# A change to a kernel

A Trainium2 kernel in raw Bass. Each change is traced through the code before it is run; then its result is given, and at the end why.

## The inputs

From the reference program:

~~~python
kernel_name = 'mk_dlrm_tower_d1_rec_r8_c60c62'
~~~

The reference program's inputs, by name, type and shape:

~~~text
r_dense_features: float32 [512, 128]
ids: int32 [512, 26]
tbl_0: float32 [1250, 128]
tbl_1: float32 [1250, 128]
tbl_2: float32 [1000, 128]
tbl_3: float32 [1000, 128]
tbl_4: float32 [1250, 128]
tbl_5: float32 [12500, 128]
tbl_6: float32 [1250, 128]
tbl_7: float32 [1000, 128]
tbl_8: float32 [1250, 128]
tbl_9: float32 [12500, 128]
tbl_10: float32 [1250, 128]
tbl_11: float32 [1000, 128]
tbl_12: float32 [1250, 128]
tbl_13: float32 [12500, 128]
tbl_14: float32 [1000, 128]
tbl_15: float32 [12500, 128]
tbl_16: float32 [12500, 128]
tbl_17: float32 [125000, 128]
tbl_18: float32 [12500, 128]
tbl_19: float32 [1250, 128]
tbl_20: float32 [12500, 128]
tbl_21: float32 [1250, 128]
tbl_22: float32 [1250, 128]
tbl_23: float32 [1250, 128]
tbl_24: float32 [1000, 128]
tbl_25: float32 [1000, 128]
W_top1: float32 [607, 512]
b_top1: float32 [512]
W_top2: float32 [512, 256]
b_top2: float32 [256]
W_top3: float32 [256, 1]
~~~

## The kernel

This version passes the check below.

~~~python
def dlrm_tower(nc, r_dense_features, ids, ids_cols, tables, W_top1, b_top1, W_top2, b_top2, W_top3, out):
    import concourse.bass as bass
    from concourse import mybir
    from contextlib import ExitStack
    fp32 = mybir.dt.float32
    i32 = mybir.dt.int32
    fp16 = mybir.dt.float16
    bf16 = mybir.dt.bfloat16
    fp32r = mybir.dt.float32r
    ALU = mybir.AluOpType
    ACT = mybir.ActivationFunctionType
    P = 128
    B, F = ids.shape
    D = tables[0].shape[1]
    H1, H2 = W_top2.shape
    NT = B // P
    QUAD = 32
    SPG = P // QUAD
    NV = F + 1
    DENSE = F
    GPT = P // SPG
    GPB = 8
    NG = GPT // GPB
    NC = F // SPG
    NK = NC * SPG
    NX = F - NK
    assert NX == 2
    N1 = H1 // P
    N2 = H2 // P
    REPEATS = {DENSE: NV, F - 1: NV + 1}
    PAD = NV + NX
    M = QUAD * (SPG - 1) + PAD
    ONE = QUAD * (SPG - 1) + NV
    HOT = [25, 24, 14, 11, 7, 3]
    HC = 8
    HP = tables[HOT[0]].shape[0] // HC
    assert all(tables[f].shape[0] == HP * HC <= 2048 for f in HOT) and HP <= P
    HS = HP // 16 * 16
    HA = 1
    HV = HC - HA
    LATE_FROM = 1
    LATE = [2]
    HOT = HOT + LATE
    LOADS = 3
    WARM = 10
    NH = len(HOT)
    NF = NH - len(LATE)
    COLD = [f for f in range(F) if f not in HOT or f in LATE]
    SLOTS = [[21, 22, 23, DENSE], [17, 18, 19, 20], [12, 13, 15, 16], [8, 9, 10], [4, 5, 6], [1, 2], [0]]
    NQ = len(SLOTS)
    AFTER = [[], [0], [1], [2, 3], [4, 5], [6]]
    assert len(AFTER) == NF and sum(AFTER, []) == list(range(NQ))
    assert sorted(sum(SLOTS, [f for f in HOT if f not in LATE])) == list(range(NV))
    def slots_of(t, q):
        return [slot for slot in SLOTS[q] if t < LATE_FROM or slot not in LATE]
    def looked_up(k):
        return slice(LATE_FROM * P if HOT[k] in LATE else 0, B)
    def runs(t, q):
        found = []
        for at, slot in enumerate(slots_of(t, q)):
            if found and found[-1][1] + found[-1][2] == slot:
                found[-1][2] += 1
            else:
                found.append([at, slot, 1])
        return found
    with ExitStack() as ctx:
        def sb(name, shape, dt=fp32):
            return ctx.enter_context(nc.sbuf_tensor(name, shape, dt))
        def ps(name, shape):
            return ctx.enter_context(nc.psum_tensor(name, shape, fp32))
        def sem(name):
            return ctx.enter_context(nc.semaphore(name))
        ids_sb = sb("ids_sb", [P, NT, F], i32)
        dense = sb("dense", [P, NT, D])
        emb = sb("emb", [P, 2, len(COLD), D])
        vecT = sb("vecT", [P, B, QUAD])
        pairs = sb("pairs", [P, NC, B])
        w1_pair = sb("w1_pair", [P, NC, H1])
        w1_dense = sb("w1_dense", [P, 2, H1])
        w1_sum = sb("w1_sum", [P, H1])
        w2 = sb("w2", [P, N1, H2])
        w3 = sb("w3", [P, N2])
        b2 = sb("b2", [P, N2])
        h1T = sb("h1T", [P, N1, B])
        h2T = sb("h2T", [P, N2, B])
        y = sb("y", [1, P, NT])
        ones_row = sb("ones_row", [1, B])
        ident = sb("ident", [P, P])
        row_int = sb("row_int", [HP, 1], i32)
        row_of = sb("row_of", [HP, 1])
        hot_ids = sb("hot_ids", [P, LOADS, B], i32)
        hot_rel = sb("hot_rel", [HP, 2, B], fp16)
        hot_far = sb("hot_far", [HP, B], bf16)
        one_hot = sb("one_hot", [HP, 2, HC, B], fp32r)
        hot_tab = sb("hot_tab", [HP, LOADS, HC, D])
        hot_part = sb("hot_part", [HP, 2, 2, HC, D], fp32r)
        filling = sb("filling", [P, 2 + HA])
        tp = [ps(f"tp{i}", [P, 4, P]) for i in range(2)]
        gram = [ps(f"gram{i}", [P, GPB, P]) for i in range(2)]
        mlp = [ps(f"mlp{i}", [P, 4, P]) for i in range(2)]
        ids_in = sem("ids_in")
        dense_in = sem("dense_in")
        gathered = [[sem(f"gathered{t}_{q}") for q in range(NQ)] for t in range(NT)]
        hot_ids_in = [sem(f"hot_ids_in{k}") for k in range(NH)]
        hot_tab_in = [sem(f"hot_tab_in{k}") for k in range(NH)]
        rows_int = sem("rows_int")
        rows_set = sem("rows_set")
        rel_set = sem("rel_set")
        one_hot_dve = sem("one_hot_dve")
        far_set = sem("far_set")
        one_hot_act = sem("one_hot_act")
        high_set = sem("high_set")
        first_high_set = sem("first_high_set")
        filling_set = sem("filling_set")
        low_set = sem("low_set")
        hot_done = sem("hot_done")
        hot_set = sem("hot_set")
        w1_in = sem("w1_in")
        wd_in = sem("wd_in")
        w23_in = sem("w23_in")
        w1_zero = sem("w1_zero")
        gaps_in = sem("gaps_in")
        ones_set = sem("ones_set")
        pads_set = sem("pads_set")
        ident_zero = sem("ident_zero")
        ident_set = sem("ident_set")
        wsum_set = sem("wsum_set")
        transposed = sem("transposed")
        vec_set = sem("vec_set")
        gram_done = sem("gram_done")
        extra_act = sem("extra_act")
        extra_dve = sem("extra_dve")
        pairs_act = sem("pairs_act")
        pairs_dve = sem("pairs_dve")
        mlp1_done = sem("mlp1_done")
        h1_act = sem("h1_act")
        h1_dve = sem("h1_dve")
        mlp2_done = sem("mlp2_done")
        h2_set = sem("h2_set")
        mlp3_done = sem("mlp3_done")
        y_set = sem("y_set")
        y_out = sem("y_out")
        block = ctx.enter_context(nc.Block())
        @block.sync
        def _(sp):
            sp.dma_start(ids_sb[:], ids.rearrange("(p t) f -> p t f", t=NT)).then_inc(ids_in, 16)
            def load_hot(k):
                table = tables[HOT[k]].rearrange("(p c) d -> p c d", c=HC)
                if k >= LOADS:
                    sp.wait_ge(rel_set, k - LOADS + 1)
                col = ids_cols[HOT[k]:HOT[k] + 1, :]
                sp.dma_start(hot_ids[:, k % LOADS, :], col.to_broadcast([P, B])).then_inc(hot_ids_in[k], 16)
                if k >= LOADS:
                    sp.wait_ge(low_set, k - LOADS + 1)
                sp.dma_start(hot_tab[0:HS, k % LOADS], table[0:HS]).then_inc(hot_tab_in[k], 16)
                sp.dma_start(hot_tab[HS:HP, k % LOADS], table[HS:HP]).then_inc(hot_tab_in[k], 16)
            for k in range(LOADS):
                load_hot(k)
            sp.dma_start(dense[:], r_dense_features.rearrange("(p t) d -> p t d", t=NT)).then_inc(dense_in, 16)
            sp.dma_start(w1_dense[:, 0], W_top1[0:D, :]).then_inc(wd_in, 16)
            sp.dma_start(w1_dense[:, 1], W_top1[W_top1.shape[0] - D:, :]).then_inc(wd_in, 16)
            sp.wait_ge(w1_zero, 1)
            row = D + F
            for i in range(NK):
                if i % 5 == 0 and LOADS + i // 5 < NH:
                    load_hot(LOADS + i // 5)
                j, c = i % SPG, i // SPG
                n = F - 1 - i
                sp.dma_start(w1_pair[QUAD * j + i + 1:QUAD * j + F, c, :], W_top1[row:row + n, :]).then_inc(w1_in, 16)
                row += n
            for j in range(SPG):
                sp.dma_start(w1_pair[QUAD * j + DENSE:QUAD * j + DENSE + 1, :, :],
                             W_top1[D + j:D + NK:SPG, :].rearrange("(o c) n -> o c n", o=1)).then_inc(w1_in, 16)
            sp.dma_start(w1_pair[NV:NV + 1, 0:NX, :],
                         W_top1[D + NK:D + F, :].rearrange("(o c) n -> o c n", o=1)).then_inc(w1_in, 16)
            sp.dma_start(w1_pair[NV + 1:NV + 2, 0, :], W_top1[row:row + 1, :]).then_inc(w1_in, 16)
            sp.dma_start(w1_pair[ONE:ONE + 1, NC - 1, :], b_top1.rearrange("(o n) -> o n", o=1)).then_inc(w1_in, 16)
            for j in range(1, SPG):
                gap = slice(QUAD * j + NV, QUAD * (j + 1))
                chunks = NC - 1 if j == SPG - 1 else NC
                sp.dma_start(pairs[gap, 0:chunks, :], w1_pair[gap, 0:chunks, :]).then_inc(gaps_in, 16)
            sp.dma_start(pairs[NV:QUAD, NX:NC, :], w1_pair[NV:QUAD, NX:NC, :]).then_inc(gaps_in, 16)
            sp.dma_start(pairs[PAD:QUAD, 0:NX, :], w1_pair[PAD:QUAD, 0:NX, :]).then_inc(gaps_in, 16)
            sp.dma_start(pairs[ONE + 1:P, NC - 1, :], w1_pair[ONE + 1:P, NC - 1, :]).then_inc(gaps_in, 16)
            sp.wait_ge(ones_set, 1)
            sp.dma_start(pairs[ONE:ONE + 1, NC - 1, :], ones_row[:]).then_inc(gaps_in, 16)
            sp.dma_start(w2[:], W_top2.rearrange("(k p) n -> p k n", p=P)).then_inc(w23_in, 16)
            with nc.allow_non_contiguous_dma(reason="two short columns"):
                sp.dma_start(w3[:], W_top3.rearrange("(k p) o -> p (k o)", p=P)).then_inc(w23_in, 16)
                sp.dma_start(b2[:], b_top2.rearrange("(k p) -> p k", p=P)).then_inc(w23_in, 16)
            sp.wait_ge(y_set, NT)
            sp.dma_start(out.rearrange("(o b) n -> o (b n)", o=1), y[:].rearrange("o p t -> o (p t)")).then_inc(y_out, 16)
            sp.wait_ge(y_out, 16)
        W1_LOADS = NK + SPG + 3
        GAP_LOADS = SPG + 3
        @block.gpsimd
        def _(pool):
            nc.gpsimd.memset(ident[:], 0.0).then_inc(ident_zero, 1)
            pool.wait_ge(ident_zero, 1)
            nc.gpsimd.affine_select(out=ident[:], in_=ident[:], compare_op=ALU.not_equal, fill=1.0,
                                    base=0, pattern=[[-1, P]], channel_multiplier=1).then_inc(ident_set, 1)
            nc.gpsimd.iota(row_int[:], [[0, 1]], base=0, channel_multiplier=-HC).then_inc(rows_int, 1)
            nc.gpsimd.memset(ones_row[:], 1.0).then_inc(ones_set, 1)
            pool.wait_ge(ids_in, 16)
            for t in range(NT):
                for q in range(NQ):
                    if t >= 2:
                        pool.wait_ge(transposed, (t - 2) * NQ + q + 1)
                    for f in slots_of(t, q):
                        if f == DENSE:
                            continue
                        nc.gpsimd.indirect_dma_start(emb[:, t % 2, COLD.index(f), :], None, tables[f],
                                                     bass.IndirectOffsetOnAxis(ids_sb[:, t, f:f + 1], 0)
                                                     ).then_inc(gathered[t][q], 16)
        def hot_psum(k):
            n = (looked_up(k).stop - looked_up(k).start) // P
            if k >= NF:
                return gram[0][:, 0:n, :]
            return gram[k // 2 % 2][:, 4 * (k % 2):4 * (k % 2) + n, :]
        def h1_psum(half):
            return mlp[half][:, 0:2]
        def h2_psum(t, n):
            return tp[1][:, 0] if t == NT - 1 and n else mlp[0][:, 2 + n]
        y_psum = mlp[1][0:1, 2]
        def block_of(t, g, s, rows, first, n):
            return gram[(t * NG + g) % 2][QUAD * s:QUAD * s + rows, first:first + n, s * F:(s + 1) * F]
        def samples(t, g, s, first, n):
            at = t * P + (g * GPB + first) * SPG + s
            return slice(at, at + SPG * (n - 1) + 1, SPG)
        def copy_extra(copy, t, g, s, first, n):
            return copy(pairs[0:PAD, 0:NX, samples(t, g, s, first, n)].rearrange("p c g -> p g c"),
                        block_of(t, g, s, PAD, first, n)[:, :, NK:F])
        def copy_columns(copy, t, g, s, j, first, n):
            return copy(pairs[QUAD * j:QUAD * j + NV, :, samples(t, g, s, first, n)].rearrange("p c g -> p g c"),
                        block_of(t, g, s, NV, first, n)[:, :, j:NK:SPG])
        def pieces(t, g):
            n = GPB // 2 if (t, g) == (NT - 1, NG - 1) else GPB
            return [(first, n) for first in range(0, GPB, n)]
        @block.scalar
        def _(act):
            def relative(k):
                cols = looked_up(k)
                act.wait_ge(hot_ids_in[k], 16)
                if k >= 2:
                    act.wait_ge(one_hot_dve, HV * (k - 1))
                    act.wait_ge(far_set, HA * (k - 1))
                nc.scalar.activation(hot_rel[:, k % 2, cols], hot_ids[0:HP, k % LOADS, cols], ACT.Identity,
                                     bias=row_of[:]).then_inc(rel_set, 1)
            def split_high(k):
                act.wait_ge(hot_tab_in[k], 32)
                if k >= 2:
                    act.wait_ge(hot_done, k - 1)
                chunks = slice(0, HC)
                if k == 0:
                    nc.scalar.copy(hot_part[:, 0, 0, 0:HC // 2], hot_tab[:, 0, 0:HC // 2]).then_inc(first_high_set, 1)
                    chunks = slice(HC // 2, HC)
                nc.scalar.copy(hot_part[:, k % 2, 0, chunks], hot_tab[:, k % LOADS, chunks]).then_inc(high_set, 1)
            def one_hots(k):
                cols = looked_up(k)
                act.wait_ge(rel_set, k + 1)
                for a in range(HA):
                    done = k * HA + a
                    if done > 0:
                        act.wait_ge(one_hot_act, done)
                    nc.scalar.activation(hot_far[:, cols], hot_rel[:, k % 2, cols], ACT.Square,
                                         bias=filling[0:HP, 2 + a:3 + a]).then_inc(far_set, 1)
                    act.wait_ge(far_set, done + 1)
                    nc.scalar.activation(one_hot[:, k % 2, HV + a, cols], hot_far[:, cols], ACT.Relu,
                                         bias=filling[0:HP, 1:2], scale=-1.0).then_inc(one_hot_act, 1)
            def hot_out(k):
                act.wait_ge(hot_done, k + 1)
                for slot in (HOT[k], REPEATS.get(HOT[k])):
                    if slot is not None:
                        last = nc.scalar.copy(vecT[:, looked_up(k), slot], hot_psum(k).rearrange("d t p -> d (t p)"))
                last.then_inc(hot_set, 1)
            def slots_out(t, q):
                act.wait_ge(transposed, t * NQ + q + 1)
                for at, slot, n in runs(t, q):
                    last = nc.scalar.copy(vecT[:, t * P:(t + 1) * P, slot:slot + n].rearrange("p b s -> p s b"),
                                          tp[(t * NQ + q) % 2][:, at:at + n, :])
                for at, slot in enumerate(slots_of(t, q)):
                    if slot in REPEATS:
                        last = nc.scalar.copy(vecT[:, t * P:(t + 1) * P, REPEATS[slot]],
                                              tp[(t * NQ + q) % 2][:, at, :])
                last.then_inc(vec_set, 1)
            def pairs_out(t, g):
                for piece, (first, n) in enumerate(pieces(t, g)):
                    act.wait_ge(gram_done, t * NG + g + 1 + piece)
                    for s in range(2):
                        copy_extra(nc.scalar.copy, t, g, s, first, n).then_inc(extra_act, 1)
                    for j in range(SPG - 1, -1, -1):
                        if j == 0:
                            act.wait_ge(extra_act, 2 * (t * NG + g + 1 + piece))
                        for s in range(2):
                            last = copy_columns(nc.scalar.copy, t, g, s, j, first, n)
                last.then_inc(pairs_act, 1)
            def h1_out(t):
                act.wait_ge(mlp1_done, 2 * t + 1)
                nc.scalar.activation(h1T[:, 0:2, t * P:(t + 1) * P], h1_psum(0), ACT.Relu).then_inc(h1_act, 1)
            def h2_out(t, k):
                act.wait_ge(mlp2_done, N2 * t + k + 1)
                act.wait_ge(w23_in, 48)
                nc.scalar.activation(h2T[:, k, t * P:(t + 1) * P], h2_psum(t, k), ACT.Relu,
                                     bias=b2[:, k:k + 1]).then_inc(h2_set, 1)
            def looked_out(k):
                hot_out(k)
                for q in AFTER[k]:
                    slots_out(0, q)
            act.wait_ge(filling_set, 2 + HA)
            nc.scalar.copy(vecT[:, :, PAD:QUAD], filling[:, 0:1].to_broadcast([P, B, QUAD - PAD])).then_inc(pads_set, 1)
            act.wait_ge(rows_set, 1)
            relative(0)
            split_high(0)
            for k in range(NF):
                one_hots(k)
                if k + 1 < NH:
                    relative(k + 1)
                    split_high(k + 1)
                if k > 0:
                    looked_out(k - 1)
            looked_out(NF - 1)
            for k in range(NF, NH):
                one_hots(k)
            for t in range(1, NT):
                pairs_out(t - 1, 0)
                slots_out(t, 0)
                pairs_out(t - 1, 1)
                slots_out(t, 1)
                pairs_out(t - 1, 2)
                pairs_out(t - 1, 3)
                if t == 1:
                    for k in range(NF, NH):
                        hot_out(k)
                slots_out(t, 2)
                h1_out(t - 1)
                slots_out(t, 3)
                for q in range(4, NQ):
                    slots_out(t, q)
                for k in range(N2):
                    h2_out(t - 1, k)
            for g in range(NG):
                pairs_out(NT - 1, g)
            h1_out(NT - 1)
            for k in range(N2):
                h2_out(NT - 1, k)
        @block.vector
        def _(dve):
            nc.vector.memset(filling[:, 0:1], 0.0).then_inc(filling_set, 1)
            nc.vector.memset(filling[:, 1:2], 1.0).then_inc(filling_set, 1)
            for a in range(HA):
                nc.vector.memset(filling[:, 2 + a:3 + a], -float(HV + a)).then_inc(filling_set, 1)
            dve.wait_ge(rows_int, 1)
            nc.vector.tensor_copy(row_of[:], row_int[:]).then_inc(rows_set, 1)
            nc.vector.memset(w1_pair[:], 0.0).then_inc(w1_zero, 1)
            def one_hots(k):
                dve.wait_ge(rel_set, k + 1)
                if k >= 2:
                    dve.wait_ge(hot_done, k - 1)
                cols = looked_up(k)
                for c in range(HV):
                    nc.vector.tensor_scalar(one_hot[:, k % 2, c, cols], hot_rel[:, k % 2, cols], float(c), None,
                                            ALU.is_equal).then_inc(one_hot_dve, 1)
            def split_low(k):
                if k == 0:
                    dve.wait_ge(first_high_set, 1)
                dve.wait_ge(high_set, k + 1)
                nc.vector.tensor_tensor(hot_part[:, k % 2, 1], hot_tab[:, k % LOADS], hot_part[:, k % 2, 0],
                                        ALU.subtract).then_inc(low_set, 1)
            for k in range(NH):
                if k == NF:
                    dve.wait_ge(wd_in, 32)
                    nc.vector.tensor_tensor(w1_sum[:], w1_dense[:, 0], w1_dense[:, 1], ALU.add).then_inc(wsum_set, 1)
                one_hots(k)
                split_low(k)
            def pairs_out(t, g):
                for piece, (first, n) in enumerate(pieces(t, g)):
                    dve.wait_ge(gram_done, t * NG + g + 1 + piece)
                    for s in range(2, SPG):
                        copy_extra(nc.vector.tensor_copy, t, g, s, first, n).then_inc(extra_dve, 1)
                    for j in range(SPG - 1, -1, -1):
                        if j == 0:
                            dve.wait_ge(extra_dve, 2 * (t * NG + g + 1 + piece))
                        for s in range(2, SPG):
                            last = copy_columns(nc.vector.tensor_copy, t, g, s, j, first, n)
                last.then_inc(pairs_dve, 1)
            def h1_out(t):
                dve.wait_ge(mlp1_done, 2 * (t + 1))
                nc.vector.tensor_scalar_max(h1T[:, 2:4, t * P:(t + 1) * P], h1_psum(1), 0.0).then_inc(h1_dve, 1)
            def y_out_of(t):
                dve.wait_ge(mlp3_done, t + 1)
                nc.vector.tensor_copy(y[:, :, t], y_psum).then_inc(y_set, 1)
            for t in range(NT):
                for g in range(NG):
                    pairs_out(t, g)
                    if t > 0 and g == 0:
                        y_out_of(t - 1)
                h1_out(t)
            y_out_of(NT - 1)
        @block.tensor
        def _(pe):
            def transposes(t, q):
                k = t * NQ + q
                if k >= 2:
                    pe.wait_ge(vec_set, k - 1)
                pe.wait_ge(gathered[t][q], 16 * sum(slot != DENSE for slot in slots_of(t, q)))
                for at, slot in enumerate(slots_of(t, q)):
                    if slot == DENSE and t == 0:
                        pe.wait_ge(dense_in, 16)
                    src = dense[:, t, :] if slot == DENSE else emb[:, t % 2, COLD.index(slot), :]
                    last = nc.tensor.transpose(tp[k % 2][:, at, :], src, ident[:])
                last.then_inc(transposed, 1)
            def look_up(k):
                if k == 0:
                    pe.wait_ge(first_high_set, 1)
                else:
                    pe.wait_ge(high_set, k + 1)
                if k >= 4:
                    pe.wait_ge(hot_set, k - 3)
                if k >= NF:
                    pe.wait_ge(pairs_act, NG - 1)
                    pe.wait_ge(pairs_dve, NG - 1)
                steps = [(part, c) for part in range(2) for c in range(HC)]
                for part, c in steps:
                    if (k, part, c) == (0, 0, HC // 2):
                        pe.wait_ge(high_set, 1)
                    if part == 0 and c < HV:
                        pe.wait_ge(one_hot_dve, HV * k + c + 1)
                    elif part == 0:
                        pe.wait_ge(one_hot_act, HA * k + c - HV + 1)
                    elif c == 0:
                        pe.wait_ge(low_set, k + 1)
                    last = nc.tensor.matmul(hot_psum(k), hot_part[:, k % 2, part, c, :],
                                            one_hot[:, k % 2, c, looked_up(k)],
                                            start=(part, c) == steps[0], stop=(part, c) == steps[-1])
                last.then_inc(hot_done, 1)
            def grams(t, g):
                k = t * NG + g
                pe.wait_ge(vec_set, NQ * (t + 1))
                if k == 0:
                    pe.wait_ge(hot_set, NF)
                    pe.wait_ge(pads_set, 1)
                elif k == NG * LATE_FROM:
                    pe.wait_ge(hot_set, NH)
                if k >= 2:
                    pe.wait_ge(pairs_act, k - 1)
                    pe.wait_ge(pairs_dve, k - 1)
                for i in range(GPB):
                    b0 = t * P + (g * GPB + i) * SPG
                    last = nc.tensor.matmul(gram[k % 2][0:M, i, 0:SPG * F],
                                            vecT[:, b0:b0 + SPG, :].rearrange("p b s -> p (b s)")[:, 0:M],
                                            vecT[:, b0:b0 + SPG, 0:F], start=True, stop=True)
                    if i + 1 in [first + n for first, n in pieces(t, g)]:
                        last.then_inc(gram_done, 1)
            def layer1_dense(t):
                if t > 0:
                    pe.wait_ge(h2_set, N2 * t)
                    pe.wait_ge(y_set, t)
                else:
                    pe.wait_ge(wsum_set, 1)
                    pe.wait_ge(vec_set, 1)
                for n in range(N1):
                    nc.tensor.matmul(h1_psum(n // 2)[:, n % 2], w1_sum[:, n * P:(n + 1) * P],
                                     vecT[:, t * P:(t + 1) * P, DENSE], start=n % 2 == 0, stop=False,
                                     skip_group_check=True)
            def layer1_pairs(t, half):
                if t == 0:
                    pe.wait_ge(gaps_in, 16 * GAP_LOADS)
                    pe.wait_ge(w1_in, 16 * W1_LOADS)
                pe.wait_ge(pairs_act, NG * (t + 1))
                pe.wait_ge(pairs_dve, NG * (t + 1))
                for n in (2 * half, 2 * half + 1):
                    for c in range(NC):
                        last = nc.tensor.matmul(h1_psum(half)[:, n % 2], w1_pair[:, c, n * P:(n + 1) * P],
                                                pairs[:, c, t * P:(t + 1) * P], start=False, stop=c == NC - 1,
                                                skip_group_check=True)
                last.then_inc(mlp1_done, 1)
            def layer2(t, parts):
                if t == 0:
                    pe.wait_ge(w23_in, 48)
                pe.wait_ge(h1_act, t + 1)
                for half in range(2):
                    if half == 1:
                        pe.wait_ge(h1_dve, t + 1)
                    for n in parts:
                        for k in (2 * half, 2 * half + 1):
                            last = nc.tensor.matmul(h2_psum(t, n), w2[:, k, n * P:(n + 1) * P],
                                                    h1T[:, k, t * P:(t + 1) * P],
                                                    start=k == 0, stop=k == N1 - 1)
                        if half == 1 and t == NT - 1:
                            last.then_inc(mlp2_done, 1)
                if t < NT - 1 and N2 - 1 in parts:
                    last.then_inc(mlp2_done, N2)
            def layer3(t):
                for k in range(N2):
                    pe.wait_ge(h2_set, N2 * t + k + 1)
                    last = nc.tensor.matmul(y_psum, w3[:, k:k + 1], h2T[:, k, t * P:(t + 1) * P],
                                            start=k == 0, stop=k == N2 - 1)
                last.then_inc(mlp3_done, 1)
            pe.wait_ge(ident_set, 1)
            for _ in range(WARM):
                nc.tensor.matmul(mlp[1][:, 0], ident[:], ident[:], start=True, stop=True)
            for k in range(NF):
                look_up(k)
                for q in AFTER[k]:
                    transposes(0, q)
            layer1_dense(0)
            for t in range(1, NT):
                grams(t - 1, 0)
                transposes(t, 0)
                if t > 1:
                    layer3(t - 2)
                grams(t - 1, 1)
                grams(t - 1, 2)
                transposes(t, 1)
                grams(t - 1, 3)
                if t > 1:
                    layer1_dense(t - 1)
                else:
                    for k in range(NF, NH):
                        look_up(k)
                transposes(t, 2)
                layer1_pairs(t - 1, 0)
                transposes(t, 3)
                layer1_pairs(t - 1, 1)
                for q in range(4, NQ - 2):
                    transposes(t, q)
                if t < NT - 1:
                    transposes(t, NQ - 2)
                    layer2(t - 1, (0,))
                    transposes(t, NQ - 1)
                    layer2(t - 1, (1,))
                else:
                    layer2(t - 1, (0,))
                    transposes(t, NQ - 2)
                    layer2(t - 1, (1,))
                    transposes(t, NQ - 1)
            for g in range(NG):
                grams(NT - 1, g)
                if g == 0:
                    layer3(NT - 2)
            layer1_dense(NT - 1)
            layer1_pairs(NT - 1, 0)
            layer1_pairs(NT - 1, 1)
            layer2(NT - 1, (0, 1))
            layer3(NT - 1)
def kernel(**inputs):
    import numpy as np
    import concourse.bacc as bacc
    from concourse import mybir
    from concourse.bass_utils import run_bass_kernel_spmd
    nc = bacc.Bacc("TRN2", target_bir_lowering=False, num_devices=1)
    arrays, aps = {}, {}
    for name, value in inputs.items():
        a = np.ascontiguousarray(value)
        arrays[f"in_{name}"] = a
        aps[name] = nc.dram_tensor(f"in_{name}", a.shape, mybir.dt.from_np(a.dtype), kind="ExternalInput").ap()
    batch, features = inputs["ids"].shape
    cols = np.ascontiguousarray(np.asarray(inputs["ids"]).reshape(128, batch // 128, features)
                                .transpose(2, 1, 0).reshape(features, batch))
    arrays["in_ids_cols"] = cols
    ids_cols = nc.dram_tensor("in_ids_cols", cols.shape, mybir.dt.from_np(cols.dtype), kind="ExternalInput").ap()
    out = nc.dram_tensor("out_y", (batch, 1), mybir.dt.float32, kind="ExternalOutput").ap()
    dlrm_tower(nc, aps["r_dense_features"], aps["ids"], ids_cols, [aps[f"tbl_{f}"] for f in range(features)],
               aps["W_top1"], aps["b_top1"], aps["W_top2"], aps["b_top2"], aps["W_top3"], out)
    return run_bass_kernel_spmd(nc, [arrays], core_ids=[0]).results[0]["out_y"]
~~~

## The check

Each version is built for the chip and then run in the instruction-level simulator with its race detector on. The run must end, and the outputs must be finite and agree with the reference within bounds. A version can fail by a data race, a semaphore race, a deadlock, NaN or inf, wrong values, a read of memory that it has not written, or a refusal by the build. The simulator fills memory that was never written with NaN and refuses most reads of bytes that still belong to an earlier tile.

## Change 1, to the kernel above

~~~diff
--- before.py
+++ after.py
@@ -233,6 +233,8 @@
         def copy_columns(copy, t, g, s, j, first, n):
             return copy(pairs[QUAD * j:QUAD * j + NV, :, samples(t, g, s, first, n)].rearrange("p c g -> p g c"),
                         block_of(t, g, s, NV, first, n)[:, :, j:NK:SPG])
+        def act_samples(t, g, j):
+            return 3 if (t, g) == (NT - 1, NG - 1) and j >= 3 else 2
         def pieces(t, g):
             n = GPB // 2 if (t, g) == (NT - 1, NG - 1) else GPB
             return [(first, n) for first in range(0, GPB, n)]
@@ -291,7 +293,7 @@
                     for j in range(SPG - 1, -1, -1):
                         if j == 0:
                             act.wait_ge(extra_act, 2 * (t * NG + g + 1 + piece))
-                        for s in range(2):
+                        for s in range(act_samples(t, g, j)):
                             last = copy_columns(nc.scalar.copy, t, g, s, j, first, n)
                 last.then_inc(pairs_act, 1)
             def h1_out(t):
@@ -380,7 +382,7 @@
                     for j in range(SPG - 1, -1, -1):
                         if j == 0:
                             dve.wait_ge(extra_dve, 2 * (t * NG + g + 1 + piece))
-                        for s in range(2, SPG):
+                        for s in range(act_samples(t, g, j), SPG):
                             last = copy_columns(nc.vector.tensor_copy, t, g, s, j, first, n)
                 last.then_inc(pairs_dve, 1)
             def h1_out(t):
~~~

### Trace

1. Hunks in order.
 - Hunk 1 adds `act_samples(t, g, j)`: 3 for the last `(t, g)` when `j >= 3`, otherwise 2.
 - Hunk 2 makes ScalarE's column loop run over `range(act_samples(t, g, j))`. It touches reads of `gram` and writes of `pairs`.
 - Hunk 3 makes VectorE's loop start at `act_samples(t, g, j)`. No semaphore, shape or allocation changes.

2. Loop values. F = NK + 2 and SPG = 128/32 = 4. The slot lists cover `range(NV)` with DENSE as the top slot, so F = 26, NC = 6, NK = 24, NV = 27, PAD = 29, GPT = 32 and NG = 4.
 - First trip, (0,0): every j returns 2, so ScalarE takes s = 0,1 and VectorE s = 2,3, as before.
 - A middle trip such as (NT-1, 2) also returns 2.
 - Last trip, (NT-1, 3): j = 3 returns 3, giving ScalarE s = 0,1,2 and VectorE s = 3. For j = 2,1,0 it returns 2. Each (j, s) is copied exactly once, so no column is lost or doubled.

3. Is the moved write ordered against the extras? `copy_extra` for s = 2 is VectorE's and writes `pairs[0:PAD, 0:NX, ...]`, partitions 0 to 28. The moved copy writes `pairs[QUAD * j:QUAD * j + NV, ...]`, partitions 96 to 122. These are disjoint. Only j = 0 overwrites extras, and `act_samples` leaves j = 0 at the old split, so the `extra_act` and `extra_dve` waits still guard the same engines.

4. Does the moved write collide with other writers of `pairs`? VectorE's j = 3, s = 3 copy uses `samples` with step SPG and start offset 3, against offset 2, so different elements. The gap DMAs for j = 3 write partitions 123 to 127, and the ones row is ONE = 123. The moved copy stops at 122. No overlap.

5. Are the source data ready, and do consumers wait? ScalarE executes `act.wait_ge(gram_done, t * NG + g + 1 + piece)` before the copy. In the last trip `pieces` gives (0,4) and (4,4), and PE increments after i = 3 and i = 7, so each half is complete. The moved copy precedes ScalarE's final j = 0 copy, which carries `pairs_act`. The page on PSUM states ScalarE's queue is strict FIFO, and `layer1_pairs` waits for both `pairs_act` and `pairs_dve` at NG * NT. Both counts stay one per (t, g).

6. Is the operand legal? Source `gram[1][64:91, first:first+4, 52:78]`, sliced `[:, :, 3:24:4]`, yields 27 x 4 x 6 fp32. The destination, rearranged, is 27 x 4 x 6. The start partitions are 64 and 96, both quadrant starts. ScalarE reads PSUM and writes SBUF, which it may do.

7. Which PSUM banks and quadrants do the two engines now share? A `gram` buffer is 8 * 128 * 4 = 4096 bytes per partition: two banks, four groups each. A piece with n = 4 is exactly one bank, so PE's writing of piece 1 stays in the other bank. Before the change ScalarE read quadrants 0 and 1, and VectorE 2 and 3. Now ScalarE's fifth instruction in each piece reads quadrant 2 of that bank.

8. What orders that read against VectorE's reads of quadrant 2? Both engines leave on the same `gram_done` value. ScalarE runs extra s=0, extra s=1, then j=3 with s=0,1,2. VectorE runs extra s=2, extra s=3, j=3 s=3, then j=2 s=2, j=2 s=3, j=1 s=2 and so on. Neither engine waits on the other's `extra_*` or `pairs_*` here. ScalarE's quadrant-2 read therefore floats against VectorE's j=2, s=2 read and its neighbours, in the same bank.

9. Are two reads harmless? As a value dependence, yes: neither writes. The Trainium skill's page "PSUM — Partial Sum Buffer" states otherwise for the bank: ScalarE-read with VectorE-read on one bank x quadrant raises `PSUM_COLLISION`, even at disjoint columns, and colliding reads return wrong data. Different quadrants run clean, which was the separation the old split by `s` gave. The short copies may miss each other in simulated time, but nothing enforces that.

10. Weighing. Semaphore counts, coverage, destinations and shapes all hold, so hang, NaN and wrong coverage are unlikely. The one fault is the unordered sharing of bank x quadrant 2 of `gram[1]` in the last group. Doubt remains whether the detector reports read against read. The forecast is a PSUM bank conflict between ScalarE and VectorE.

Verdict before the run: it fails with a data race (chance of passing: 39 in 100).

### Result

The version failed with a data race.

~~~text
PsumBankConflict: PSUM bank conflict (core 0): Activation READ(gram1) and the earlier DVE READ(gram1) both use PSUM bank 4, partitions 64-95, and nothing orders them: the earlier instruction is DVE instruction #224 and engine Activation is only synchronized with DVE instructions through #208.
Prior Instruction I-1074 : DVE TensorCopy out=[dt.float32@pairs_set+98786:[[3072, 27], [4, 4], [512, 6]]] in=[dt.float32@gram1_set+65589:[[1024, 27], [128, 4], [4, 6]]] 
Current Instruction I-761 : ACT TensorCopy out=[dt.float32@pairs_set+295394:[[3072, 27], [4, 4], [512, 6]]] in=[dt.float32@gram1_set+65591:[[1024, 27], [128, 4], [4, 6]]] 
~~~

## Trying a fix

Steps 8 and 9 found this. Activation's 65591 is the moved j=3, s=2 read; DVE's 65589 is j=1, s=2, both in bank 4, partitions 64-95. Activation must start after DVE's extras and finish before DVE's j=2, s=2, in both pieces.

~~~diff
--- before.py
+++ after.py
@@ -131,4 +131,5 @@
         extra_act = sem("extra_act")
         extra_dve = sem("extra_dve")
+        third_read = sem("third_read")
         pairs_act = sem("pairs_act")
         pairs_dve = sem("pairs_dve")
@@ -295,5 +296,9 @@
                             act.wait_ge(extra_act, 2 * (t * NG + g + 1 + piece))
                         for s in range(act_samples(t, g, j)):
+                            if s == 2:
+                                act.wait_ge(extra_dve, 2 * (t * NG + g + 1 + piece))
                             last = copy_columns(nc.scalar.copy, t, g, s, j, first, n)
+                            if s == 2:
+                                last.then_inc(third_read, 1)
                 last.then_inc(pairs_act, 1)
             def h1_out(t):
@@ -383,4 +388,6 @@
                         if j == 0:
                             dve.wait_ge(extra_dve, 2 * (t * NG + g + 1 + piece))
+                        if j == SPG - 2 and act_samples(t, g, j + 1) > 2:
+                            dve.wait_ge(third_read, piece + 1)
                         for s in range(act_samples(t, g, j), SPG):
                             last = copy_columns(nc.vector.tensor_copy, t, g, s, j, first, n)
~~~

The extras that VectorE counts precede ScalarE's quadrant-2 read, and `third_read` holds VectorE's next quadrant-2 read until that one completes; its j=3, s=3 copy stays in quadrant 3. The new risk is a wait cycle or a wrong count. The extras need nothing from ScalarE in that piece, `third_read` reaches 1 and 2, and later increments follow the counted ones, so a pass is likely. Chance of passing: 93 in 100.

The patched version passed the check.

The run confirms that waits in both directions close the conflict in both pieces; no hunk was tested alone, and the patched version was not run on a chip. The patch cures the fault and keeps the moved copy. Of VectorE's copies in the piece, only j=3, s=3 can still overlap the moved copy, and the wait on `extra_dve` also covers the s = 3 extra, in quadrant 3. "Activation must start after DVE's extras and finish before DVE's j=2, s=2" is too strong: a handoff after VectorE's last quadrant-2 read of the piece would also do.

## Why change 1 failed

The rule comes from the message and the Trainium skill's page "PSUM — Partial Sum Buffer": ScalarE and VectorE may not use one PSUM bank and 32-partition quadrant unordered, reads included. In the passing kernel `range(2)` and `range(2, SPG)` kept the engines in separate quadrants. On a chip, overlapping reads of this kind raise `PSUM_COLLISION` and mostly return wrong data (this kernel on a chip: not run).

The trace in hindsight. Steps 7 and 8 decided it: step 7 found ScalarE's fifth instruction entering quadrant 2, and step 8 found no wait between it and VectorE's reads there. Both hold. Step 8 named the j=2, s=2 read "and its neighbours"; the read in the message is one of those neighbours.

The failing result settles the doubt in step 10: the detector does report read against read. It also settles the remark in step 9 that the copies might miss each other in time, since the check asks for an order.

To carry over. When copies out of PSUM are moved between ScalarE and VectorE, list the bank and 32-partition quadrant each engine reads or writes between shared waits, counting read against read. Either move every access to that quadrant of the bank together, or order the moved read by a semaphore against the other engine's accesses there before it and after it.
